# A change to a kernel

A Trainium2 kernel in Tile. Each change is traced through the code before it is run; then its result is given, and at the end why.

## The inputs

From the reference program:

~~~python
kernel_name = 'mk_gnn_preln_d4_gnn_512_7e2ca1'
~~~

The reference program's inputs, by name, type and shape:

~~~text
x: float32 [4096, 512]
src: int32 [65536]
dst: int32 [65536]
edge_attr_64: float32 [65536, 64]
L0_gnn_W: float32 [8, 512, 64]
L0_gnn_a: float32 [8, 128, 1]
L1_gnn_weight: float32 [512, 512]
L2_gnn_W1: float32 [1088, 512]
L2_gnn_b1: float32 [512]
L2_gnn_W2: float32 [512, 512]
L2_gnn_b2: float32 [512]
L2_gnn_W3: float32 [1024, 512]
L2_gnn_b3: float32 [512]
L2_gnn_W4: float32 [512, 512]
L2_gnn_b4: float32 [512]
L2_gnn_gamma: float32 [512]
L2_gnn_beta: float32 [512]
L3_gnn_W: float32 [512, 512]
L3_gnn_b: float32 [512]
~~~

## The kernel

This version passes the check below. Parts that the changes do not touch are left out, as marked.

~~~python
import math
from contextlib import ExitStack
import concourse.bass as bass
import concourse.tile as tile
from concourse import mybir
from concourse.bass import ds
from concourse.masks import make_identity
from concourse._compat import with_exitstack
F32 = mybir.dt.float32
BF16 = mybir.dt.bfloat16
F32R = mybir.dt.float32r
I32 = mybir.dt.int32
AF = mybir.ActivationFunctionType
OP = mybir.AluOpType
AX = mybir.AxisListType
PSUM = bass.MemoryType.PSUM
DRAM = bass.MemoryType.DRAM
P = 128
EPS = 1e-5
SAFE_RANGE = 60.0
def reversed_last(ap):
    dims = [list(d) for d in ap.ap]
    step, n = dims[-1]
    dims[-1] = [-step, n]
    return bass.AP(tensor=ap.tensor, offset=ap.offset + step * (n - 1), ap=dims)
# ... lines 26 to 49 left out
):
    nc = tc.nc
    N, D = x.shape
    E, DE = edge_attr.shape
    H, _, F = w0.shape
    KC = D // P
    NB = N // P
    W = E // P
    TS, TD = W + 2 * NB, W + NB
    TS_MAIN, TD_MAIN = W + NB, W + NB // 2
    LIMITS = ((28, 17), (230, 10))
    assert N == 4096 and E == 65536 and D == 512 and W == 512
    DA = D + H + 2
    HW = DA // 2
    EA = DE + 6
    const = ctx.enter_context(tc.tile_pool(name="const", bufs=1))
    keep_pool = ctx.enter_context(tc.tile_pool(name="keep", bufs=1))
    dram = ctx.enter_context(tc.tile_pool(name="dram", bufs=1, space=DRAM))
    nc.scalar.preload_act_table_set("natural_log_exp_and_others")
    ident = const.tile([P, P], F32, name="ident")
    make_identity(nc, ident)
    row_i = const.tile([P, P], F32, name="row_i")
    nc.gpsimd.iota(row_i, pattern=[[1, P]], base=0, channel_multiplier=0,
                   allow_small_or_imprecise_dtypes=True)
    acc = keep_pool.tile([P, NB, DA], F32, name="acc")
    dis = keep_pool.tile([P, NB], F32, name="dis")
    d_eid = keep_pool.tile([P, TD], I32, name="d_eid")
    bi_d = keep_pool.tile([1, TD], I32, name="bi_d")
    more = keep_pool.tile([1, 2], I32, name="more")
    late = keep_pool.tile([1, 2], I32, name="late")
    by_src = ctx.enter_context(ExitStack())
    src_pool = by_src.enter_context(tc.tile_pool(name="by_src", bufs=1))
    s_dst = src_pool.tile([P, TS], I32, name="s_dst")
    s_loc = src_pool.tile([P, TS], F32, name="s_loc")
    s_new = src_pool.tile([P, TS], F32, name="s_new")
    bi_s = src_pool.tile([1, TS], I32, name="bi_s")
    ends = src_pool.tile([P, 2, W], I32, name="ends")
    sg = src_pool.tile([P, 8], F32, name="sg")
    turns = src_pool.tile([P, 7, P], F32, name="turns")
    edge_of = src_pool.tile([P, NB], F32, name="edge_of")
    ones = src_pool.tile([P, P], F32, name="ones")
    G = -(-TS // P)
    aug = dram.tile([E + 1, EA], F32, name="aug")
    x1 = dram.tile([N, D], F32, name="x1")
    x2 = dram.tile([N, D], F32, name="x2")
    line = [dram.tile([(n + 1) * P], F32, name=f"line{o}") for o, n in ((0, TS), (1, TD))]
    S_BLOCK = P * N
    D_BLOCK = E
    PADS = (NB * S_BLOCK, (NB + 1) * D_BLOCK)
    def by_order(o, pool, ppool):
# ... lines 100 to 102 left out
        blk_i = pool.tile([P, W], I32, name="blk_i")
        nc.vector.tensor_scalar(blk_i, end, 7, None, op0=OP.logical_shift_right)
        blk_f = pool.tile([P, W], F32, name="blk_f")
        nc.vector.tensor_copy(blk_f, blk_i)
        yield
        key = pool.tile([P, W], F32, name="key", bufs=2)
        if o == 0:
            both = pool.tile([P, 2, W], F32, name="both")
# ... lines 111 to 113 left out
        else:
            eid = pool.tile([P, W], F32, name="eid")
# ... lines 116 to 120 left out
        signs = pool.tile([P, NB], F32, name="signs")
        counted = 0
        def count(n):
            nonlocal counted
            for b in range(counted, min(counted + n, NB)):
                junk = pool.tile([P, W], F32, name="junk", bufs=1)
                nc.scalar.activation(junk, blk_f, AF.Sign, bias=edge_of[:, b:b + 1], accum_out=signs[:, b:b + 1])
            counted += n
        def exchanged(cur, d, mirror=False):
            nxt = pool.tile([P, W], F32, name="key", bufs=2)
            c, n = (t.rearrange("p (g two d) -> p g two d", two=2, d=d) for t in (cur, nxt))
            turn = reversed_last if mirror else (lambda ap: ap)
            nc.vector.tensor_tensor(n[:, :, 0, :], c[:, :, 0, :], turn(c[:, :, 1, :]), op=OP.min)
            nc.vector.tensor_tensor(turn(n[:, :, 1, :]), c[:, :, 0, :], turn(c[:, :, 1, :]), op=OP.max)
            return nxt
        def turned(cur, by):
            ps = ppool.tile([P, 4, P], F32, name="turn")
            for c in range(4):
                if by is None:
                    nc.tensor.transpose(ps[:, c, :], cur[:, c * P:(c + 1) * P], ident)
                else:
                    nc.tensor.matmul(ps[:, c, :], cur[:, c * P:(c + 1) * P], by, start=True, stop=True)
            nxt = pool.tile([P, W], F32, name="key", bufs=2)
            nc.scalar.copy(nxt, ps.rearrange("p c q -> p (c q)"))
            return nxt
# ... lines 146 to 169 left out
        fill = pool.tile([P, rows + 1], F32, name="fill")
# ... lines 171 to 179 left out
        tot_ps = ppool.tile([P, NB], F32, name="turn")
        nc.tensor.matmul(tot_ps, ones, signs, start=True, stop=True)
        upto = pool.tile([P, NB], F32, name="upto")
        nc.vector.tensor_scalar(upto, tot_ps, -0.5, float(E // 2), op0=OP.mult, op1=OP.add)
        cnt = pool.tile([P, NB], F32, name="cnt")
        nc.vector.tensor_copy(cnt[:, 0:1], upto[:, 0:1])
        nc.vector.tensor_sub(cnt[:, 1:], upto[:, 1:], upto[:, :-1])
        ntl = pool.tile([P, NB], F32, name="ntl")
        ntl_i = pool.tile([P, NB], I32, name="ntl_i")
# ... lines 189 to 192 left out
        gap = pool.tile([P, NB], F32, name="gap")
        nc.vector.scalar_tensor_tensor(gap, ntl, float(-P), cnt, op0=OP.mult, op1=OP.add)
        yield
        til = pool.tile([P, NB], F32, name="til")
        nc.vector.tensor_tensor_scan(til, ntl, ntl, 0.0, OP.add, OP.bypass)
        over = pool.tile([1, 1], F32, name="over")
        nc.vector.tensor_scalar(over, til[:1, NB - 1:], float(MAIN), None, op0=OP.is_gt)
        nc.vector.tensor_copy(more[:, o:o + 1], over)
        limit = pool.tile([1, NB], F32, name="limit")
# ... lines 202 to 207 left out
        tile_i = pool.tile([P, G], F32, name="tile_i")
        nc.gpsimd.iota(tile_i, pattern=[[P, G]], base=0, channel_multiplier=1,
                       allow_small_or_imprecise_dtypes=True)
        blk = pool.tile([P, G], F32, name="blk")
        off = pool.tile([P, G], F32, name="off")
        for g in range(G):
            junk = pool.tile([P, NB - 1], F32, name="junk_b")
            nc.vector.tensor_scalar(junk, til[:, :NB - 1], tile_i[:, g:g + 1], None,
                                    op0=OP.is_le, op1=OP.add, accum_out=blk[:, g:g + 1])
            junk = pool.tile([P, NB - 1], F32, name="junk_b")
# ... lines 218 to 220 left out
        nc.vector.scalar_tensor_tensor(off, tile_i, float(P), off, op0=OP.mult, op1=OP.add)
        off_i = pool.tile([P, G], I32, name="off_i")
        nc.vector.tensor_copy(off_i, off)
        nc.vector.tensor_scalar(off_i, off_i, (rows - 1) * P, None, op0=OP.min)
        bi_row = pool.tile([1, G, P], F32, name="bi_row")
        for g in range(G):
            bi_ps = ppool.tile([1, P], F32, name="turn")
# ... lines 228 to 232 left out
        win = pool.tile([P, G, P + 1], F32, name="win")
# ... lines 234 to 240 left out
        def placed(into, what):
            for g in range(0, G, 4):
                n = min(4, G - g)
                ps = ppool.tile([P, n, P], F32, name="turn")
                for k in range(n):
                    nc.tensor.transpose(ps[:, k, :], what[:, g + k, :], ident)
                yield
                cols = slice(g * P, min((g + n) * P, TT))
                nc.vector.tensor_copy(into[:, cols], ps.rearrange("p g t -> p (g t)")[:, :cols.stop - cols.start])
        blk_bc = blk.unsqueeze(2).to_broadcast([P, G, P])
        val = pool.tile([P, G, P], F32, name="val")
# ... lines 252 to 258 left out
        cur_i = pool.tile([P, G, P], I32, name="cur_i")
        nc.vector.tensor_copy(cur_i, cur)
        low = pool.tile([P, G, P], I32, name="low")
# ... lines 262 to 265 left out
        loc = pool.tile([P, G, P], F32, name="loc")
# ... lines 267 to 269 left out
        new = pool.tile([P, G, P], F32, name="new")
# ... lines 271 to 275 left out
    def attributes(pool):
        rows_of = lambda ap: ap.rearrange("(p c) d -> p c d", p=P)
        three = pool.tile([P, W, 3], I32, name="three")
# ... lines 279 to 281 left out
        none = pool.tile([1, EA], F32, name="none")
# ... lines 283 to 287 left out
        CH = 16
        for c in range(0, W, CH):
            row = pool.tile([P, CH, EA], F32, name="row", bufs=4)
# ... lines 291 to 297 left out
        def __init__(self, *work):
            self.work = list(work)
        def step(self):
            for w in list(self.work):
                if next(w, StopIteration) is StopIteration:
                    self.work.remove(w)
        def finish(self):
            while self.work:
                self.step()
    def faster(work):
        for _ in work:
            yield
            next(work, None)
            next(work, None)
            yield
# ... lines 313 to 318 left out
    p_i = src_pool.tile([P, 1], I32, name="p_i")
    nc.gpsimd.iota(p_i, pattern=[[0, 1]], base=0, channel_multiplier=1)
    bits = src_pool.tile([P, 8], I32, name="bits")
# ... lines 322 to 327 left out
    odd = src_pool.tile([P, 1], F32, name="odd")
    nc.vector.tensor_scalar(odd, sg[:, 0:1], -1.5, 1.5, op0=OP.mult, op1=OP.add)
    def stats(pool, st, ap):
        six = pool.tile([P, 6], F32, name="six")
        nc.vector.bn_stats(six, ap)
        nc.vector.bn_aggr(st, six)
    def rsqrt(pool, o, ap, n):
        root = pool.tile([P, n], F32, name="root")
        nc.scalar.activation(root, ap, AF.Ln)
        nc.scalar.activation(o, root, AF.Exp, scale=-0.5)
        nc.vector.tensor_mul(root, o, o)
        nc.vector.tensor_mul(root, root, ap)
        nc.vector.tensor_scalar(root, root, -0.5, 1.5, op0=OP.mult, op1=OP.add)
        nc.vector.tensor_mul(o, o, root)
    BG = 4
    class Norm:
        def __init__(self, pool, rows):
            self.st = pool.tile([P, BG, 2], F32, name="st")
            for j, ap in enumerate(rows):
                stats(pool, self.st[:, j, :], ap)
            var = self.st[:, :, 1]
            nc.vector.tensor_scalar(var, var, EPS, None, op0=OP.add)
            self.rstd = pool.tile([P, BG], F32, name="rstd")
            rsqrt(pool, self.rstd, var, BG)
        def rows(self, j, o, ap):
            nc.vector.tensor_scalar(o, ap, self.st[:, j, 0:1], self.rstd[:, j:j + 1],
                                    op0=OP.subtract, op1=OP.mult)
    def relu_t(pool, ppool, hn, relu=True):
        ps = ppool.tile([P, KC, P], F32, name="tr")
        for k in range(KC):
            nc.tensor.transpose(ps[:, k, :], hn[:, k * P:(k + 1) * P], ident)
        h_t = pool.tile([P, KC, P], F32, name="h_t")
        nc.scalar.activation(h_t, ps, AF.Relu if relu else AF.Copy)
        return h_t
    def load_w(pool, name, ap):
        t = pool.tile([P, ap.shape[0] // P, D], F32, name=name)
        nc.sync.dma_start(t, ap.rearrange("(k p) d -> p k d", p=P))
        return t
    def row_bc(pool, name, ap):
        t = pool.tile([P, D], F32, name=name)
        nc.sync.dma_start(t, ap.partition_broadcast(P))
        return t
    def product(ps, h_t, w_sb, k0=0, start=True, stop=True):
        for k in range(KC):
            nc.tensor.matmul(ps, h_t[:, k, :], w_sb[:, k0 + k, :],
                             start=start and k == 0, stop=stop and k == KC - 1)
    def one_hots(pool, loc, t0, n, bufs=None, ids=None, dtype=F32):
        oh = pool.tile([P, n, P], dtype, name="oh", bufs=bufs)
        nc.vector.tensor_tensor(oh, (row_i if ids is None else ids).unsqueeze(1).to_broadcast([P, n, P]),
                                loc[:, t0:t0 + n].unsqueeze(2).to_broadcast([P, n, P]), op=OP.is_equal)
        return oh
    def gather(dst_ap, table, idx):
        nc.gpsimd.indirect_dma_start(out=dst_ap, out_offset=None, in_=table,
                                     in_offset=bass.IndirectOffsetOnAxis(ap=idx, axis=0))
    ENGINES = {mybir.EngineType.PE, mybir.EngineType.Activation, mybir.EngineType.DVE, mybir.EngineType.Pool}
    def block_of(eng, bi, t):
        return eng.value_load(bi[:, t:t + 1], min_val=0, max_val=NB - 1)
    def add_to(b, ps):
        into = acc[:, ds(b, 1), :D].rearrange("p b d -> p (b d)")
        nc.vector.tensor_add(into, into, ps)
    def in_two(o, main, total, run):
        run(0, main)
        with tc.If(nc.values_load(more[:, o:o + 1], min_val=0, max_val=1) > 0):
            run(main, total)
    def blocks_of(ap, b, n=BG):
        return ap[b * P:(b + n) * P].rearrange("(b p) d -> p b d", p=P)
    htab = dram.tile([N, D + H], F32, name="htab")
    l0_pool = ctx.enter_context(ExitStack())
    node_pool = l0_pool.enter_context(tc.tile_pool(name="node", bufs=1))
    node = node_pool.tile([P, NB, 3, H], F32, name="node")
    wide_range = node_pool.tile([1, 1], I32, name="wide_range")
    def project(lp, lps):
        xs = {}
        def load(g):
            xs[g] = lp.tile([P, BG, D], F32, name="xt", bufs=3)
            nc.sync.dma_start(xs[g], blocks_of(x, g * BG))
        load(0)
        w_sb = lp.tile([P, KC, D], F32, name="w_sb", bufs=1)
        for h in range(H):
            nc.sync.dma_start(w_sb[:, :, h * F:(h + 1) * F], w0[h].rearrange("(k p) f -> p k f", p=P))
        wa = lp.tile([P, KC, 2, H], F32, name="wa", bufs=1)
        def weights_of_scores():
            for j in range(2):
                a_bc = lp.tile([P, H, F], F32, name="a_bc")
                nc.sync.dma_start(a_bc, a0[:, j * F:(j + 1) * F, 0].partition_broadcast(P))
                for k in range(KC):
                    t = lp.tile([P, H, F], F32, name="w_a")
                    nc.vector.tensor_mul(t, w_sb[:, k, :].rearrange("p (h f) -> p h f", h=H), a_bc)
                    nc.vector.reduce_sum(wa[:, k, j, :], t, axis=AX.X)
                    if k % 2:
                        yield
        class Later:
            def __init__(self, g):
                self.x = xs.pop(g)
                self.st = lp.tile([P, BG, 2], F32, name="st")
                self.rstd = lp.tile([P, BG], F32, name="rstd")
                self.root = lp.tile([P, BG], F32, name="root")
# ... lines 425 to 438 left out
        def put_away(b, ps, s_ps):
            nc.scalar.copy(acc[:, b, :D], ps)
            nc.vector.tensor_copy(node[:, b, 0:3:2, :], s_ps)
            nc.sync.dma_start(htab[b * P:(b + 1) * P, :D], acc[:, b, :D])
        def norms():
# ... lines 444 to 447 left out
            for g in range(NB // BG):
# ... lines 449 to 452 left out
                for j in range(BG):
                    hn = lp.tile([P, D], F32, name="hn")
# ... lines 455 to 472 left out
        for b in range(NB):
            ps = lps.tile([P, D], F32, name="wh_ps")
# ... lines 475 to 487 left out
            s_ps = lps.tile([P, 2, H], F32, name="s_ps")
# ... lines 489 to 495 left out
    with tc.tile_pool(name="sort", bufs=1) as sp, tc.tile_pool(name="sort_ps", bufs=1, space=PSUM) as spp, \
            tc.tile_pool(name="l0", bufs=2) as lp, tc.tile_pool(name="l0_ps", bufs=2, space=PSUM) as lps, \
            tc.tile_pool(name="attr", bufs=1) as ap_, tc.manual_schedule(engines=ENGINES):
# ... lines 499 to 504 left out
        ext = lp.tile([P, 2, H], F32, name="ext", bufs=1)
        neg = lp.tile([P, NB, H], F32, name="neg", bufs=1)
# ... lines 507 to 509 left out
        ext_ps = lps.tile([2 * H, P], F32, name="s_ps")
        nc.tensor.transpose(ext_ps, ext.rearrange("p j h -> p (j h)"), ident)
        top = lp.tile([2 * H, 1], F32, name="top", bufs=1)
        nc.vector.reduce_max(top, ext_ps, axis=AX.X)
        top_ps = lps.tile([1, 2, H], F32, name="s_ps")
        nc.tensor.transpose(top_ps.rearrange("p j h -> p (j h)"), top, ident[:2 * H, :2 * H])
        tops = lp.tile([1, 2, H], F32, name="tops", bufs=1)
        nc.vector.tensor_copy(tops, top_ps)
        rng = lp.tile([1, H], F32, name="rng", bufs=1)
        nc.vector.tensor_add(rng, tops[:, 0, :], tops[:, 1, :])
        widest = lp.tile([1, 1], F32, name="widest", bufs=1)
# ... lines 521 to 524 left out
    def greatest_scores(ctx):
        gp = ctx.enter_context(tc.tile_pool(name="wide", bufs=1))
        gps = ctx.enter_context(tc.tile_pool(name="wide_ps", bufs=1, space=PSUM))
        far = gp.tile([P, NB, H], F32, name="far")
        nc.vector.tensor_copy(far, node[:, :, 2, :])
        one = gp.tile([P, P], F32, name="one")
        nc.vector.memset(one, 1.0)
        with tc.For_i(0, TS, 1) as t:
            rows = gp.tile([P, D + H], F32, name="far_rows")
            idx = gp.tile([P, 1], I32, name="far_idx")
            nc.vector.tensor_copy(idx, s_dst[:, ds(t, 1)])
            gather(rows, htab, idx)
            oh = gp.tile([P, P], F32, name="far_oh")
            loc = gp.tile([P, 1], F32, name="far_loc")
            nc.vector.tensor_copy(loc, s_loc[:, ds(t, 1)])
            nc.vector.tensor_scalar(oh, row_i, loc, None, op0=OP.is_equal)
            oh_ps = gps.tile([P, P], F32, name="far_ps")
            nc.tensor.transpose(oh_ps, oh, ident)
            lim = gp.tile([P, P], F32, name="far_lim")
            nc.vector.tensor_scalar(lim, oh_ps, 2e38, -1e38, op0=OP.mult, op1=OP.add)
            most = gp.tile([P, H], F32, name="far_most")
            for h in range(H):
                dg = gp.tile([P, P], F32, name="far_dg")
                nc.vector.tensor_scalar(dg, ident, rows[:, D + h:D + h + 1], None, op0=OP.mult)
                sd_ps = gps.tile([P, P], F32, name="far_sd")
                nc.tensor.matmul(sd_ps, one, dg, start=True, stop=True)
                sd = gp.tile([P, P], F32, name="far_s")
                nc.vector.tensor_tensor(sd, lim, sd_ps, op=OP.min)
                nc.vector.reduce_max(most[:, h:h + 1], sd, axis=AX.X)
            near = gp.tile([1, 1], I32, name="far_bi")
# ... lines 555 to 558 left out
        own = gp.tile([P, NB, H], F32, name="own")
# ... lines 560 to 571 left out
    node3 = node_pool.tile([P, NB, 3, 2 * H], BF16, name="node3")
    with tc.tile_pool(name="parts", bufs=1) as lp:
        rest = lp.tile([P, NB, 2 * H], F32, name="rest")
# ... lines 575 to 579 left out
    GT = 8
    ACT_HEADS = 2
    VH = H - ACT_HEADS
    def attend(first, last):
        @with_exitstack
        def run(ctx):
            ep = ctx.enter_context(tc.tile_pool(name="edge", bufs=2))
            eps = ctx.enter_context(tc.tile_pool(name="edge_ps", bufs=2, space=PSUM))
            kept = ctx.enter_context(tc.tile_pool(name="edge_keep", bufs=1, space=PSUM))
            both_ps = kept.tile([P, P + 2 * GT * H], F32, name="both_ps")
            ids_ps = both_ps[:, :P]
            w_ps = both_ps[:, P:].rearrange("p (k t h) -> p k t h", k=2, t=GT)
            nc.scalar.copy(ids_ps, row_i)
            groups = (last - first) // GT
            ctx.enter_context(tc.manual_schedule(engines=ENGINES))
            def at(g):
                return first + g * GT
            def fetch(g):
                rows = ep.tile([P, GT, DA], F32, name="rows", bufs=4)
                for j in range(GT):
                    gather(rows[:, j, :D + H], htab, s_dst[:, at(g) + j:at(g) + j + 1])
                return rows
            def turn(oh):
                made = []
                for j in range(0, GT, 4):
                    t_ps = eps.tile([P, 4, P], F32, name="t_ps")
                    for k in range(4):
                        nc.tensor.transpose(t_ps[:, k, :], oh[:, j + k, :], ident)
                    made.append(t_ps)
                return made
            def turned(g, made):
                oh_t = ep.tile([P, GT, P], BF16, name="oh_t")
                for j, t_ps in enumerate(made):
                    nc.scalar.copy(oh_t[:, 4 * j:4 * j + 4, :], t_ps)
                of = ep.tile([P, GT // 2, 3, 2 * H], BF16, name="of")
                for j in range(0, GT, 2):
                    b = block_of(nc.scalar, bi_s, at(g) + j)
                    nc.scalar.copy(of[:, j // 2], node3[:, ds(b, 1)].rearrange("p b k c -> p (b k) c"))
                return oh_t, of
            def source_parts(oh_t, of):
                e_ps = eps.tile([P, GT, 3, 2 * H], F32, name="e_ps", bufs=1)
                for j in range(GT):
                    nc.tensor.matmul(e_ps[:, j].rearrange("p k c -> p (k c)"), oh_t[:, j, :],
                                     of[:, j // 2].rearrange("p k c -> p (k c)"), start=True, stop=True)
                return e_ps
            def scores(rows, e_ps):
                near = ep.tile([P, GT, 2 * H], F32, name="near")
                nc.vector.reduce_sum(near, e_ps.rearrange("p t k c -> p t c k"), axis=AX.X)
                u = ep.tile([P, GT, H], F32, name="u")
                nc.vector.tensor_add(u, near[:, :, :H], rows[:, :, D:D + H])
                nc.vector.scalar_tensor_tensor(u, u, 0.2, u, op0=OP.mult, op1=OP.max)
                nc.vector.tensor_sub(u, u, near[:, :, H:])
                nc.vector.tensor_scalar(u, u, SAFE_RANGE + 10.0, None, op0=OP.min)
                nc.scalar.activation(u, u, AF.Exp)
                nc.scalar.copy(rows[:, :, D + H:], one2.unsqueeze(1).to_broadcast([P, GT, 2]))
                return u
            def weights(g, rows, u):
                w = w_ps[:, g % 2]
                nc.vector.tensor_mul(w, u, s_new[:, at(g):at(g) + GT].unsqueeze(2).to_broadcast([P, GT, H]))
                nc.scalar.copy(rows[:, :, D:D + H], w)
            def weigh_last(j, rows):
                two = rows[:, j:j + 2]
                for k in range(2):
                    for h in range(VH, H):
                        nc.scalar.activation(two[:, k, h * F:(h + 1) * F], two[:, k, h * F:(h + 1) * F], AF.Copy,
                                             scale=two[:, k, D + h:D + h + 1])
            def weigh(g, j, rows):
                part = rows[:, j:j + 2, :VH * F].rearrange("p t (h f) -> p t h f", h=VH)
                nc.vector.tensor_mul(part, part,
                                     w_ps[:, g % 2, j:j + 2, :VH].unsqueeze(3).to_broadcast([P, 2, VH, F]))
            def add_up(g, j, rows, oh):
                ps = eps.tile([P, 2, D], F32, name="sum_ps")
                for c in range(2):
                    for k in range(2):
                        nc.tensor.matmul(ps[:, c, :HW], oh[:, j + k, :], rows[:, j + k, c * HW:(c + 1) * HW],
                                         start=k == 0, stop=k == 1)
                return ps
            def keep(g, j, ps):
                b = block_of(nc.vector, bi_s, at(g) + j)
                into = acc[:, ds(b, 1), :].rearrange("p b (c d) -> p (b c) d", c=2)
                nc.vector.tensor_add(into, into, ps[:, :, :HW])
            rows, ohs, sums = {}, {}, {}
            for g in range(-3, groups + 1):
                now = lambda k: 0 <= k < groups
                if now(g + 3):
                    rows[g + 3] = fetch(g + 3)
                if now(g + 1):
                    made = turn(ohs[g + 1])
                if now(g):
                    weigh(g, 0, rows[g])
                    sums[0] = add_up(g, 0, rows[g], ohs[g])
                    weigh_last(2, rows[g])
                    weigh(g, 2, rows[g])
                if now(g - 1):
                    keep(g - 1, 6, sums.pop(6))
                    del rows[g - 1], ohs[g - 1]
                if now(g + 1):
                    parts = turned(g + 1, made)
                if now(g):
                    sums[2] = add_up(g, 2, rows[g], ohs[g])
                    weigh_last(4, rows[g])
                    weigh(g, 4, rows[g])
                    keep(g, 0, sums.pop(0))
                if now(g + 2):
                    ohs[g + 2] = one_hots(ep, s_loc, at(g + 2), GT, 3, ids_ps)
                if now(g + 1):
                    e_ps = source_parts(*parts)
                if now(g):
                    sums[4] = add_up(g, 4, rows[g], ohs[g])
                if now(g + 1):
                    u = scores(rows[g + 1], e_ps)
                if now(g):
                    weigh_last(6, rows[g])
                    weigh(g, 6, rows[g])
                    keep(g, 2, sums.pop(2))
                    sums[6] = add_up(g, 6, rows[g], ohs[g])
                if now(g + 1):
                    weights(g + 1, rows[g + 1], u)
# ... lines 698 to 701 left out
    one2 = node_pool.tile([P, 2], F32, name="one2")
# ... lines 703 to 705 left out
    def sum_edges(table, idx, loc, bi, pair, beside=None, follow=None):
        U = 4
        def run(first, last):
            with tc.tile_pool(name="edge", bufs=3) as ep, tc.tile_pool(name="edge_ps", bufs=4, space=PSUM) as eps, \
                    tc.tile_pool(name="beside", bufs=1) as bp, \
                    tc.tile_pool(name="beside_ps", bufs=1, space=PSUM) as bps, \
                    tc.manual_schedule(engines=ENGINES):
                groups = (last - first) // U
                got, ohs = {}, {}
                side = Side(*(beside(bp, bps) if beside and first == 0 else ()))
                for i in range(-4, groups):
                    if i + 4 < groups:
                        g = got[i + 4] = ep.tile([P, U, D], F32, name="g", bufs=6)
                        for j in range(U):
                            t = first + (i + 4) * U + j
                            gather(g[:, j, :], table, idx[:, t:t + 1])
                    if 0 <= i + 1 < groups:
                        ohs[i + 1] = one_hots(ep, loc, first + (i + 1) * U, U)
                    if i < 0:
                        continue
                    g, oh = got.pop(i), ohs.pop(i)
                    for j in range(0, U, pair):
                        ps = eps.tile([P, D], F32, name="sum_ps")
                        for k in range(pair):
                            nc.tensor.matmul(ps, oh[:, j + k, :], g[:, j + k, :], start=k == 0, stop=k == pair - 1)
                        add_to(block_of(nc.vector, bi, first + i * U + j), ps)
                        side.step()
                        if follow and first == 0:
                            follow(first + i * U + j + pair)
                side.finish()
        return run
    ytab = dram.tile([N, D], F32, name="ytab")
    with tc.tile_pool(name="l1_w", bufs=1) as wp, tc.tile_pool(name="l1", bufs=2) as lp, \
            tc.tile_pool(name="l1_ps", bufs=2, space=PSUM) as lps:
        w_sb = load_w(wp, "w_sb", w_l1)
        rsqrt(lp, dis, acc[:, :, D + H], NB)
        rden = wp.tile([P, NB, H], F32, name="rden")
        nc.vector.reciprocal(rden, acc[:, :, D:D + H])
        for b0 in range(0, NB, BG):
            xt = lp.tile([P, BG, D], F32, name="xt")
            nc.sync.dma_start(xt, blocks_of(x, b0))
            for j in range(BG):
# ... lines 748 to 751 left out
                top = lp.tile([P, 1], F32, name="top")
                nc.vector.reduce_max(top, row, axis=AX.X)
                nc.vector.tensor_scalar(top, top, -1.0, None, op0=OP.mult)
                whole = lp.tile([P, 1], F32, name="whole")
                nc.scalar.activation(row, row, AF.Exp, bias=top, accum_out=whole)
                nc.vector.reciprocal(whole, whole)
                nc.vector.scalar_tensor_tensor(xt[:, j, :], row, whole, xt[:, j, :], op0=OP.mult, op1=OP.add)
            nc.sync.dma_start(blocks_of(x1, b0), xt)
            norm = Norm(lp, [xt[:, j, :] for j in range(BG)])
            for j in range(BG):
                b = b0 + j
                hn = lp.tile([P, D], F32, name="hn")
                norm.rows(j, hn, xt[:, j, :])
                ps = lps.tile([P, D], F32, name="y_ps")
                product(ps, relu_t(lp, lps, hn), w_sb)
                nc.scalar.activation(acc[:, b, :D], ps, AF.Copy, scale=dis[:, b:b + 1])
                nc.sync.dma_start(ytab[b * P:(b + 1) * P, :], acc[:, b, :D])
    ptab = dram.tile([N, D], F32, name="ptab")
    qtab = dram.tile([N, D], F32, name="qtab")
    h2 = dram.tile([N, D], F32, name="h2")
    class Between:
        AHEAD, APART = 2, 8
        def __init__(self, pool, ppool):
            self.pool, self.ppool, self.next, self.xs, self.going, self.since = pool, ppool, 0, {}, [], self.APART
            for b in range(self.AHEAD):
                self.load(b)
            self.w1_sb = load_w(pool, "w1_sb", w1[:2 * D])
            self.b1_bc = row_bc(pool, "b1_bc", b1)
        def load(self, b):
            if b < NB:
                self.xs[b] = self.pool.tile([P, D], F32, name="x_mid", bufs=self.AHEAD + 2)
                nc.sync.dma_start(self.xs[b], x1[b * P:(b + 1) * P, :])
        def block(self, b):
            pool, rows = self.pool, slice(b * P, (b + 1) * P)
            xt = self.xs.pop(b)
            hn = pool.tile([P, D], F32, name="h_mid", bufs=2)
            nc.scalar.activation(hn, acc[:, b, :D], AF.Relu, scale=dis[:, b:b + 1])
            yield
            nc.vector.tensor_add(xt, xt, hn)
            nc.sync.dma_start(x2[rows, :], xt)
            st = pool.tile([P, 2], F32, name="st_mid", bufs=2)
            stats(pool, st, xt)
            nc.vector.tensor_scalar(st[:, 1:], st[:, 1:], EPS, None, op0=OP.add)
            root = pool.tile([P, 1], F32, name="root_mid", bufs=2)
            rstd = pool.tile([P, 1], F32, name="rstd_mid", bufs=2)
            nc.scalar.activation(root, st[:, 1:], AF.Ln)
            nc.scalar.activation(rstd, root, AF.Exp, scale=-0.5)
            self.load(b + self.AHEAD)
            yield
# ... lines 801 to 808 left out
            ps = self.ppool.tile([P, KC, P], F32, name="turn_mid", bufs=1)
            for k in range(KC):
                nc.tensor.transpose(ps[:, k, :], hn[:, k * P:(k + 1) * P], ident)
            h_t = pool.tile([P, KC, P], F32, name="ht_mid", bufs=2)
            nc.scalar.copy(h_t, ps)
            yield
            for k0, tab in ((0, ptab), (KC, qtab)):
                ps = self.ppool.tile([P, D], F32, name="pq_ps", bufs=2)
# ... lines 817 to 820 left out
                pq = pool.tile([P, D], F32, name="pq", bufs=2)
# ... lines 822 to 827 left out
        def step(self):
            for w in list(self.going):
                if next(w, StopIteration) is StopIteration:
                    self.going.remove(w)
        def follow(self, tiles):
            self.since += 1
            if (self.next < NB and self.since >= self.APART
                    and tiles >= LIMITS[0][0] + LIMITS[0][1] * self.next):
                self.going.append(self.block(self.next))
                self.next, self.since = self.next + 1, 0
            self.step()
        def the_rest(self):
            while self.next < NB or self.going:
                if self.next < NB and (len(self.going) < 2 or not self.next % 2):
                    self.going.append(self.block(self.next))
                    self.next += 1
                self.step()
                self.step()
                self.step()
    U2 = 4
    HALF = DE + 3
    ahead = ExitStack()
    eg_pool = ahead.enter_context(tc.tile_pool(name="ends_of", bufs=4, side="right"))
    def fetch_ends(first, i, pool=eg_pool):
        eg = pool.tile([P, U2 // 2, 2 * HALF], F32, name="eg")
        for j in range(U2):
            t = first + i * U2 + j
            nc.gpsimd.indirect_dma_start(
                out=eg[:, j // 2, (j % 2) * HALF:(j % 2 + 1) * HALF], out_offset=None,
                in_=aug.rearrange("e c -> (e c)").unsqueeze(0),
                in_offset=bass.IndirectOffsetOnAxis(ap=d_eid[:, t:t + 1], axis=1))
        return eg
    with tc.tile_pool(name="between", bufs=1) as bp, tc.tile_pool(name="between_ps", bufs=1, space=PSUM) as bps, \
            tc.manual_schedule(engines=ENGINES):
        between = Between(bp, bps)
        sum_edges(ytab, s_dst, s_loc, bi_s, 2, lambda pool, ppool: (by_order(1, pool, ppool),),
                  between.follow)(0, TS_MAIN)
        begun = {i: fetch_ends(0, i) for i in range(3)}
        between.the_rest()
    with tc.If(nc.values_load(late[:, 0:1], min_val=0, max_val=1) > 0):
        sum_edges(ytab, s_dst, s_loc, bi_s, 2)(TS_MAIN, TS)
        with tc.tile_pool(name="redo", bufs=1) as bp, tc.tile_pool(name="redo_ps", bufs=1, space=PSUM) as bps:
            Between(bp, bps).the_rest()
    by_src.close()
    dst_pool = ctx.enter_context(tc.tile_pool(name="by_dst", bufs=1))
    d_src = dst_pool.tile([P, TD], I32, name="d_src")
    d_loc = dst_pool.tile([P, TD], F32, name="d_loc")
    zero = const.tile([P, NB // 2], F32, name="zero")
    nc.gpsimd.memset(zero, 0.0)
    half_pi = const.tile([P, 1], F32, name="half_pi")
    nc.vector.memset(half_pi, math.pi / 2)
    nc.vector.memset(acc[:, :NB // 2, :D], 0.0)
    nc.scalar.activation(acc[:, NB // 2:, :D], zero.unsqueeze(2).to_broadcast([P, NB // 2, D]), AF.Copy)
    with ExitStack() as l2:
        l2.enter_context(ahead)
        wp = l2.enter_context(tc.tile_pool(name="l2_w", bufs=1))
        w1e = wp.tile([P, D], F32, name="w1e")
# ... lines 885 to 889 left out
        def messages(ctx, first, last, fetched=None):
            lp = ctx.enter_context(tc.tile_pool(name="l2", bufs=2))
            lps = ctx.enter_context(tc.tile_pool(name="l2_ps", bufs=2, space=PSUM))
            ends_pool = eg_pool if fetched else ctx.enter_context(tc.tile_pool(name="ends_more", bufs=4))
            NG = (last - first) // U2
            def end_of(eg, j, k):
                at = k if j % 2 == 0 else HALF + DE + k
                return eg.bitcast(I32)[:, j // 2, at:at + 1]
            def fetch_rows(eg):
                pg = lp.tile([P, U2, D], F32, name="pg", bufs=4)
                for j in range(U2):
                    gather(pg[:, j, :], ptab, end_of(eg, j, 0))
                return pg
            def add_rows(eg, pg):
                for j in range(U2):
                    nc.gpsimd.indirect_dma_start(
                        out=pg[:, j, :], out_offset=None, in_=qtab,
                        in_offset=bass.IndirectOffsetOnAxis(ap=end_of(eg, j, 1), axis=0), compute_op=OP.add)
            def keep_ends(i, eg):
                r = slice(first + i * U2, first + (i + 1) * U2)
                two = lambda ap: ap.rearrange("p (u t) -> p u t", t=2)
                eg_i = eg.bitcast(I32)
                nc.vector.tensor_copy(two(d_src[:, r]), eg_i[:, :, 0::HALF + DE])
                nc.vector.tensor_copy(two(d_loc[:, r]), eg_i[:, :, 2::HALF + DE])
            def turn_attributes(eg):
                et_ps = lps.tile([P, U2 // 2, P], F32, name="tr_ps")
                for j in range(U2 // 2):
                    nc.tensor.transpose(et_ps[:, j, :], eg[:, j, 3:3 + 2 * DE], ident)
                et = lp.tile([P, U2 // 2, P], F32, name="et")
                nc.scalar.copy(et, et_ps)
                return et
            def attribute_products(et):
                made = []
                for j in range(U2):
                    ps = lps.tile([P, D], F32, name="small_ps", bufs=4)
                    half = slice((j % 2) * DE, (j % 2 + 1) * DE)
                    nc.tensor.matmul(ps, et[half, j // 2, :], w1e[half, :], start=True, stop=True)
                    made.append(ps)
                return made
            def turn_h(j, h):
                h_ps = lps.tile([P, KC, P], F32, name="tr_ps")
                for k in range(KC):
                    nc.tensor.transpose(h_ps[:, k, :], h[:, j, k * P:(k + 1) * P], ident)
                h_t = lp.tile([P, KC, P], F32, name="h_t", bufs=4)
                nc.scalar.copy(h_t, h_ps)
                return h_t
            def second_product(h_t):
                m_ps = lps.tile([P, D], F32, name="m_ps")
                product(m_ps, h_t, w2_sb)
                return m_ps
            def in_parts(m):
                parts = lp.tile([P, 2, 2, D], F32R, name="parts", bufs=2)
                nc.vector.tensor_copy(parts[:, 0], m)
                nc.vector.tensor_sub(parts[:, 1], m, parts[:, 0].bitcast(F32))
                return parts
            def add_message(t, oh, parts):
                ps = lps.tile([P, D], F32, name="small_ps", bufs=4)
                for k in range(2):
                    nc.tensor.matmul(ps, oh, parts[:, k], start=k == 0, stop=k == 1)
                add_to(block_of(nc.vector, bi_d, t), ps)
            def first_mish(pg, qg):
                nc.scalar.activation(qg, qg, AF.Arctan)
                nc.scalar.activation(qg, qg, AF.Sin, bias=half_pi, scale=-2.0)
                nc.vector.tensor_mul(pg, pg, qg)
            def begin_mish(i):
                h[i] = rows.pop(i)
                s = lp.tile([P, U2, D], F32, name="qg", bufs=2)
                nc.scalar.activation(s, h[i], AF.Sigmoid, scale=-1.0)
                return h[i], s
            fetched, rows, h, z, h_t = dict(fetched or {}), {}, {}, {}, {}
            pg, qg, left = None, None, []
            ctx.enter_context(tc.manual_schedule(engines=ENGINES))
            for i in range(-3, NG + 3):
# ... lines 963 to 965 left out
                if now(i + 3) and i + 3 not in fetched:
                    fetched[i + 3] = fetch_ends(first, i + 3, ends_pool)
                if now(i + 2):
                    add_rows(fetched[i + 2], rows[i + 2])
# ... lines 970 to 973 left out
                if now(i - 2):
                    mz = z.pop(i - 2)
                    t = lp.tile([P, U2, D], F32, name="t", bufs=1)
                    nc.scalar.activation(t, mz, AF.Sigmoid, scale=-1.0)
                if now(i - 1):
                    hh = h.pop(i - 1)
                    zz = z[i - 1] = lp.tile([P, U2, D], F32, name="z", bufs=2)
# ... lines 981 to 990 left out
                if now(i - 2):
                    oh = one_hots(lp, d_loc, first + (i - 2) * U2, U2, bufs=1, dtype=F32R)
                    nc.scalar.activation(t, t, AF.Arctan)
                if now(i + 1):
# ... lines 995 to 1004 left out
                if now(i - 2):
                    nc.scalar.activation(t, t, AF.Sin, bias=half_pi, scale=-2.0)
                    nc.vector.tensor_mul(mz[:, :2], mz[:, :2], t[:, :2])
                    parts = [in_parts(mz[:, :2])]
                if now(i - 1):
                    nc.vector.tensor_add(zz[:, 2, :], ps2, b2_bc)
                if now(i) and i > 0:
                    nc.scalar.activation(qg, qg, AF.Sin, bias=half_pi, scale=-2.0)
                    nc.vector.tensor_mul(pg[:, :2], pg[:, :2], qg[:, :2])
                if now(i - 1):
# ... lines 1015 to 1035 left out
    ztab = dram.tile([N, D], F32, name="ztab")
    x3 = dram.tile([N, D], F32, name="x3")
    with ExitStack() as end:
        R = 2
        own = dict(reuse_waits="tile")
        wp = end.enter_context(tc.tile_pool(name="l2_end_w", bufs=1, **own))
        lp = end.enter_context(tc.tile_pool(name="l2_end", bufs=2, **own))
        lps = end.enter_context(tc.tile_pool(name="l2_end_ps", bufs=2, space=PSUM, **own))
        def load_h(p):
            t = lp.tile([P, R, D], F32, name="h2_sb", bufs=3)
            nc.sync.dma_start(t, blocks_of(h2, p * R, R))
            return t
        h = {}
        w3_sb = wp.tile([P, 2 * KC, D], F32, name="w3_sb")
# ... lines 1050 to 1052 left out
        b3_sb = wp.tile([P, KC], F32, name="b3_sb")
# ... lines 1054 to 1060 left out
        class Norm2:
            def __init__(self, rows):
                self.st = lp.tile([P, R, 2], F32, name="st2")
# ... lines 1064 to 1067 left out
                down = lp.tile([P, R], F32, name="down2")
                nc.vector.tensor_scalar(down, var, -0.5, None, op0=OP.mult)
                self.rstd = lp.tile([P, R], F32, name="rstd2")
                half = lp.tile([P, R], F32, name="half2")
                nc.vector.tensor_scalar(half.bitcast(I32), var.bitcast(I32), 1, None, op0=OP.logical_shift_right)
                nc.vector.tensor_scalar(self.rstd.bitcast(I32), half.bitcast(I32), -1.0, float(0x5f375a00),
                                        op0=OP.mult, op1=OP.add)
                for _ in range(3):
# ... lines 1076 to 1078 left out
            def rows(self, j, o, ap):
                nc.vector.tensor_scalar(o, ap, self.st[:, j, 0:1], self.rstd[:, j:j + 1],
                                        op0=OP.subtract, op1=OP.mult)
        def turned(name, rows, func):
            ps = lps.tile([P, KC, R, P], F32, name="tr")
            for k in range(KC):
                for j in range(R):
                    nc.tensor.transpose(ps[:, k, j, :], rows[:, j, k * P:(k + 1) * P], ident)
            t = lp.tile([P, KC, R * P], F32, name=name)
            nc.scalar.activation(t.rearrange("p k n -> p (k n)"), ps.rearrange("p k r n -> p (k r n)"), func)
            return t
# ... lines 1090 to 1092 left out
        for p in range(groups + 4):
            now = lambda k: 0 <= k < groups
            if now(p):
# ... lines 1096 to 1098 left out
                a_t[p] = turned("a_t", acc[:, p * R:(p + 1) * R, :D], AF.Copy)
                nc.gpsimd.tensor_add(h[p], h[p], b4_bc.unsqueeze(1).to_broadcast([P, R, D]))
            if now(p - 1):
                hh, aa = h_t.pop(p - 1), a_t.pop(p - 1)
                u_ps = [lps.tile([P, KC // 2, R * P], F32, name="u_ps") for _ in range(2)]
                zu = lp.tile([P, KC, R * P], F32, name="zu")
                for m in (0, 2, 1, 3):
                    part = u_ps[m // 2][:, m % 2, :]
                    for k in range(2 * KC):
                        nc.tensor.matmul(part, w3_sb[:, k, m * P:(m + 1) * P],
                                         (hh if k < KC else aa)[:, k % KC, :], start=k == 0, stop=k == 2 * KC - 1)
                    nc.scalar.activation(zu[:, m, :], part, AF.Identity, bias=b3_sb[:, m:m + 1])
                t = u[p - 1] = lp.tile([P, KC, R * P], F32, name="u_t")
                nc.scalar.activation(t, zu, AF.Sigmoid, scale=-1.0)
                nc.scalar.activation(t, t, AF.Arctan)
                nc.scalar.activation(t, t, AF.Sin, bias=half_pi, scale=-2.0)
            if now(p - 2):
                b0 = (p - 2) * R
                xs[p - 2] = lp.tile([P, R, D], F32, name="xs", bufs=3)
                nc.sync.dma_start(xs[p - 2], blocks_of(x2, b0, R))
                bc = lambda ap: ap.unsqueeze(1).to_broadcast([P, R, D])
                nc.gpsimd.tensor_add(xs[p - 2], xs[p - 2], bc(beta_bc))
                hh, uu = h.pop(p - 2), u.pop(p - 2)
                for j in range(R):
                    o_ps = lps.tile([P, D], F32, name="o_ps")
# ... lines 1124 to 1128 left out
            if now(p - 2):
# ... lines 1130 to 1140 left out
                h3[p - 2] = lp.tile([P, R, D], F32, name="h3", bufs=3)
                for j in range(R):
                    norm.rows(j, h3[p - 2][:, j, :], xt[:, j, :])
            if now(p - 4):
                b0 = (p - 4) * R
                h3_t = turned("h3_t", h3.pop(p - 4), AF.Relu)
                for j in range(R):
                    o_ps = lps.tile([P, D], F32, name="o_ps")
                    product(o_ps, h3_t[:, :, j * P:(j + 1) * P], wl_sb)
                    y = acc[:, b0 + j, :D]
                    d = dis[:, b0 + j:b0 + j + 1]
                    nc.scalar.activation(y, o_ps, AF.Copy, scale=d)
                    nc.vector.scalar_tensor_tensor(y, bl_bc, d, y, op0=OP.mult, op1=OP.add)
                nc.sync.dma_start(blocks_of(ztab, b0, R), acc[:, b0:b0 + R, :D])
    class Ending:
        def __init__(self, pool, ahead):
            self.pool, self.ahead, self.next, self.xs, self.ready = pool, ahead, 0, {}, []
            for b in range(ahead):
                self.load(b)
        def load(self, b):
            if b < NB:
                self.xs[b] = self.pool.tile([P, D], F32, name="x_end", bufs=self.ahead + 3)
                nc.sync.dma_start(self.xs[b], x3[b * P:(b + 1) * P, :])
        def follow(self, tiles):
            if tiles % 4:
                return
            self.finish()
            while self.next < NB and tiles >= LIMITS[1][0] + LIMITS[1][1] * self.next:
                self.begin()
        def begin(self):
            b, self.next = self.next, self.next + 1
            t = self.pool.tile([P, D], F32, name="t_end", bufs=4)
            nc.scalar.activation(t, acc[:, b, :D], AF.Relu, scale=dis[:, b:b + 1])
            self.ready.append((b, t))
        def finish(self):
            for b, t in self.ready:
                xt = self.xs.pop(b)
                nc.vector.tensor_add(xt, xt, t)
                nc.sync.dma_start(out[b * P:(b + 1) * P, :], xt)
                self.load(b + self.ahead)
            self.ready = []
        def the_rest(self):
            self.finish()
            while self.next < NB:
                self.begin()
                self.finish()
    with tc.tile_pool(name="l3_end", bufs=1) as lp:
        ending = Ending(lp, 6)
        sum_edges(ztab, d_src, d_loc, bi_d, 1, follow=ending.follow)(0, TD_MAIN)
        ending.the_rest()
    with tc.If(nc.values_load(late[:, 1:2], min_val=0, max_val=1) > 0):
        sum_edges(ztab, d_src, d_loc, bi_d, 1)(TD_MAIN, TD)
        with tc.tile_pool(name="l3_late", bufs=1) as lp:
            Ending(lp, 6).the_rest()
_INS = ["x", "src", "dst", "edge_attr_64", "L0_gnn_W", "L0_gnn_a", "L1_gnn_weight", "L2_gnn_W1", "L2_gnn_b1",
        "L2_gnn_W2", "L2_gnn_b2", "L2_gnn_W3", "L2_gnn_b3", "L2_gnn_W4", "L2_gnn_b4", "L2_gnn_gamma",
        "L2_gnn_beta", "L3_gnn_W", "L3_gnn_b"]
_OUTS = [((4096, 512), "float32")]
def kernel(**inputs):
# ... lines 1200 to 1206 left out
    for name in _INS:
# ... lines 1208 to 1214 left out
        args.append(nc.dram_tensor(f"in_{name}_dram", a.shape, _mybir.dt.from_np(a.dtype), kind="ExternalInput").ap())
    for i, (shape, dtype) in enumerate(_OUTS):
        dt = _mybir.dt.from_np(_np.dtype(dtype))
        args.append(nc.dram_tensor(f"out_{i}_dram", shape, dt, kind="ExternalOutput").ap())
# ... lines 1219 to 1224 left out
~~~

## The check

Each version is built for the chip and then run in the instruction-level simulator with its race detector on. The run must end, and the outputs must be finite and agree with the reference within bounds. A version can fail by a data race, a semaphore race, a deadlock, NaN or inf, wrong values, a read of memory that it has not written, or a refusal by the build. The simulator fills memory that was never written with NaN and refuses most reads of bytes that still belong to an earlier tile. Tile gives a tile its slot at its first write; tiles of one tag take their slots in the order in which the code first writes them, while other ready work may be reordered; a deadlock over slots is found when the kernel is built.

## Change 1, to the kernel above

~~~diff
--- before.py
+++ after.py
@@ -703,8 +703,15 @@
     nc.vector.memset(one2, 1.0)
     in_two(0, TS_MAIN, TS, attend)
     l0_pool.close()
+    nc.vector.tensor_scalar(s_loc, s_loc, -1.0, None, op0=OP.mult)
     def sum_edges(table, idx, loc, bi, pair, beside=None, follow=None):
         U = 4
+        def made_one_hots(pool, minus, t0):
+            oh = pool.tile([P, U, P], F32, name="oh")
+            for j in range(U):
+                nc.scalar.activation(oh[:, j, :], row_i, AF.Abs, bias=minus[:, t0 + j:t0 + j + 1])
+            nc.scalar.activation(oh, oh, AF.Relu, scale=-1.0, bias=1.0)
+            return oh
         def run(first, last):
             with tc.tile_pool(name="edge", bufs=3) as ep, tc.tile_pool(name="edge_ps", bufs=4, space=PSUM) as eps, \
                     tc.tile_pool(name="beside", bufs=1) as bp, \
@@ -720,7 +727,7 @@
                             t = first + (i + 4) * U + j
                             gather(g[:, j, :], table, idx[:, t:t + 1])
                     if 0 <= i + 1 < groups:
-                        ohs[i + 1] = one_hots(ep, loc, first + (i + 1) * U, U)
+                        ohs[i + 1] = made_one_hots(ep, loc, first + (i + 1) * U)
                     if i < 0:
                         continue
                     g, oh = got.pop(i), ohs.pop(i)
@@ -1184,6 +1191,7 @@
             while self.next < NB:
                 self.begin()
                 self.finish()
+    nc.vector.tensor_scalar(d_loc, d_loc, -1.0, None, op0=OP.mult)
     with tc.tile_pool(name="l3_end", bufs=1) as lp:
         ending = Ending(lp, 6)
         sum_edges(ztab, d_src, d_loc, bi_d, 1, follow=ending.follow)(0, TD_MAIN)
~~~

### Trace

1. The hunks.
 - After `l0_pool.close()`: an in-place VectorE multiply by -1 of all of `s_loc`, [P, TS] fp32.
 - In `sum_edges`: new `made_one_hots`, which takes a tile of tag `oh` ([P, 4, P] fp32, pool `edge`, bufs 3), with four Abs activations and one Relu on ScalarE.
 - The call in `run` now uses it in place of VectorE `one_hots`.
 - Before `l3_end`: an in-place multiply by -1 of all of `d_loc`, [P, TD] fp32.

2. Is the arithmetic right? For column t, `bias=minus[:, t]` is -loc, so Abs gives |q - loc|. Relu with scale -1.0 and bias 1.0 gives max(0, 1 - |q - loc|). For loc = 5: q = 5 gives 1, while q = 4 and 6 give 0. All values are small integers, exact in fp32. A padding value at an integer outside 0..127 gives a zero row. The Trainium skill lists ScalarE as `func(scale * in + bias)` with immediate or [P,1] pointer operands, so the operands fit.

3. Does the table set matter? The skill's ScalarE page says abs and relu appear in every set as filler, so neither needs a function missing from the active set. This closes.

4. Is a slot or order cycle made? Tag `oh` has three slots as before. At i = -1 the tile for group 0 is made, at i = 0 that for group 1, at i = 1 that for group 2; at i = 2 group 3 takes the slot of group 0. That slot waits on PE matmuls of group 0, already issued at i = 0. Those need `sum_ps` slots freed by VectorE `add_to`, earlier in code. ScalarE work of `follow` and `side` comes after in code and is not needed by those matmuls. No printed line closes a cycle.

5. Who else reads `s_loc` with its old sign? `greatest_scores` and `attend` read it before the negation. The later printed readers are the two `sum_edges(ytab, ...)` calls, both wanting the minus sign. Negation occurs once, before both. By `placed`, whose `cols` run to `min((g + n) * P, TT)`, it is filled to the end TT that `by_order` uses. TT's own definition is left out, but `bi_s`, `s_loc` and the line of order 0 are sized TS. The sign is consistent.

6. Who reads `d_loc` with its old sign? The `one_hots(lp, d_loc, ...)` in `messages`, before the negation. Both L3 calls follow it. The sign is consistent here as well.

7. Has every byte of `d_loc` been written before the negation? `dst_pool` creates `d_loc` at [P, TD] with TD = 512 + 32 = 544. The only printed write is `nc.vector.tensor_copy(two(d_loc[:, r]), ...)` in `keep_ends`, with r four columns from `first + i * U2`. For a call over 0..528 (TD_MAIN = 512 + 16), NG = 132: the first trip writes 0..3, a middle one i = 66 writes 264..267, the last i = 131 writes 524..527. Columns 528..543 belong to a second call.

8. Is the second call unconditional? The call itself is left out. `in_two` runs `run(0, main)` and then puts `run(main, total)` under `tc.If(... more[:, o:o + 1] ... > 0)`. `messages` has the two shapes of that use: `fetched` given with `eg_pool`, or none, with pool `ends_more`. `more` is set by `is_gt` of the tile total against MAIN. With 65536 edges in 32 blocks the total is 512 plus about half a tile per block, near 528, so the branch may well not be taken.

9. What does the added instruction then read? All 544 columns, 528..543 included. `dst_pool` opens after `by_src.close()`, so those bytes may be freed ones of that pool or never written ones. The earlier code never touched them outside `tc.If(nc.values_load(late[:, 1:2]...) > 0)`, which reads TD_MAIN..TD. No printed memset covers the tail.

10. Weighing: the one-hot arithmetic, signs and slots hold. The whole-tile negation of `d_loc` meets 16 unwritten columns whenever the tail branch is skipped. That read would be refused at that instruction, before L3. If the data takes the branch, every column is written and the version would pass. The forecast is a read of unwritten or foreign bytes.

Verdict before the run: it reads memory that it has not written, or goes out of bounds (chance of passing: 27 in 100).

### Result

The version read memory that it had not written, or went out of bounds.

~~~text
RuntimeError: Attempt to read data for sbuf tensor d_loc_26417 (id: 2166) accessed memory that's potentially conflicting with
  - s_loc_81 (line 83, id: 15)
~~~

## Trying a fix

Steps 7 to 10 found this fault. The message's `d_loc_26417` (id 2166) is the read of the whole-tile negation; `s_loc_81` (line 83, id 15) is the earlier owner of bytes under the tail, columns 528..543, which the main pass never writes.

~~~diff
--- before.py
+++ after.py
@@ -1192,5 +1192,5 @@
                 self.begin()
                 self.finish()
-    nc.vector.tensor_scalar(d_loc, d_loc, -1.0, None, op0=OP.mult)
+    nc.vector.tensor_scalar(d_loc[:, :TD_MAIN], d_loc[:, :TD_MAIN], -1.0, None, op0=OP.mult)
     with tc.tile_pool(name="l3_end", bufs=1) as lp:
         ending = Ending(lp, 6)
@@ -1198,4 +1198,5 @@
         ending.the_rest()
     with tc.If(nc.values_load(late[:, 1:2], min_val=0, max_val=1) > 0):
+        nc.vector.tensor_scalar(d_loc[:, TD_MAIN:], d_loc[:, TD_MAIN:], -1.0, None, op0=OP.mult)
         sum_edges(ztab, d_src, d_loc, bi_d, 1)(TD_MAIN, TD)
         with tc.tile_pool(name="l3_late", bufs=1) as lp:
~~~

The first negation covers columns 0..527, all written by the 132 main groups; the second covers 528..543 only inside the branch that already read them. Each column is negated once before its use. No tile or slot is added. What remains is the L3 sums, which the first fault hid: the left-out padding value of `d_loc` must be an integer outside 0..127. That is likely, so passing is expected. Chance of passing: 88 in 100.

The patched version passed the check.

The pass confirms that the whole-tile read was the fault; the patched version was not run on a chip. The patch cures it: the tail is negated only where it is used, and nothing of the change is given up. The forecast's "must be an integer outside 0..127" is false: any value at most -1 or at least 128 gives a zero row. That main groups write 0..527 rests on left-out calls.

## Why change 1 failed

The deciding rule, from the check's description, is that most reads of bytes still belonging to an earlier tile are refused, this one among them. Creating `d_loc` does not make its unwritten columns its own.

Before the change, the L3 read of these columns stood behind `late[:, 1:2]`.

A chip would likely not be harmed by the added read (not run): the multiply is in place, and stale tail values are used only under `late`, as before the change.

The trace in hindsight. The forecast was right. Steps 7 to 9 decided it, and the 544, 528, 132 and 524..527 recount correctly.

Step 9, "never touched them outside" the `late` branch, is likely false, the calls being left out: a tail run of `messages` writes them in `keep_ends` and reads them in `one_hots(lp, d_loc, ...)`. Step 4, "comes after in code", is false: with `pair` 2, `side.step()` and `follow` after j = 0 stand before the matmuls of j = 2 in the same group. Its "Those need `sum_ps` slots freed by VectorE `add_to`" is false of group 0: `edge_ps` has four slots, and that group's two or four `sum_ps` tiles are the first to take them.

Steps 7 and 8 rested on the left-out `messages` calls, and "near 528" was a guess about data; step 5 rested on left-out `placed` and `greatest_scores` calls. The failing result and the pass of the patched version together settle that the unconditional read of the tail was what the check refused; the message itself names no columns.

To carry over. When a change adds an operation that reads a whole tile, compare its range with the columns that are written on every path that reaches it, especially where a tail is filled and read only under a runtime condition.
